# A change to a kernel

A Trainium2 kernel in Tile. Each change is traced through the code before it is run; then its result is given, and at the end why.

## The inputs

From the reference program:

~~~python
kernel_name = 'mk_conv_seq_d2_conv_nchw128_68a323'
~~~

The reference program's inputs, by name, type and shape:

~~~text
x: float32 [4, 128, 128, 128]
L0_conv_ln1_g: float32 [128]
L0_conv_ln1_b: float32 [128]
L0_conv_w_qkv: float32 [128, 384]
L0_conv_w_out: float32 [128, 128]
L0_conv_b_out: float32 [128]
L0_conv_ln2_g: float32 [128]
L0_conv_ln2_b: float32 [128]
L0_conv_w_p0: float32 [128, 256]
L0_conv_b_p0: float32 [256]
L0_conv_dw_k: float32 [256, 1, 5, 5]
L0_conv_bn_g: float32 [256]
L0_conv_bn_b: float32 [256]
L0_conv_w_p2: float32 [256, 128]
L0_conv_b_p2: float32 [128]
L1_conv_w1: float32 [128, 128, 3, 3]
L1_conv_w2: float32 [128, 128, 3, 3]
L1_conv_gamma1: float32 [128]
L1_conv_beta1: float32 [128]
L1_conv_gamma2: float32 [128]
L1_conv_beta2: float32 [128]
~~~

## The kernel

This version passes the check below. Parts that the changes do not touch are left out, as marked.

~~~python
from contextlib import ExitStack, nullcontext
import concourse.bass as bass
import concourse.tile as tile
from concourse import bass_isa, mybir
from concourse.masks import make_identity
from concourse._compat import with_exitstack
F32 = mybir.dt.float32
F8 = mybir.dt.float8e4
AF = mybir.ActivationFunctionType
ALU = mybir.AluOpType
AX = mybir.AxisListType
P = 128
HEADS = 4
HD = P // HEADS
RS = 16
STEP = RS - 2
NR = (P - RS) // STEP + 1
NT = RS * RS
RB = 4
LB = 8
NBLK = P // RB
NU2 = NBLK // 2
QW = P + 2
LN_EPS = 1e-5
BN_EPS = 1e-5
ROUND = 12582912.0
N_TAPS = 25
MAX_SCORE = 64.0
GR = 16
CW = P // 2
KD = 2 * (GR + 4)
NCK = 8
NG = P // GR + 1
UW = 4 * NG * CW - CW
MANUAL = {mybir.EngineType.PE, mybir.EngineType.Activation, mybir.EngineType.DVE, mybir.EngineType.SP}
def row_chunks(start, stop, n=RB):
    return [(r, min(n, stop - r)) for r in range(start, stop, n)]
# ... lines 38 to 65 left out
):
    nc = tc.nc
    B = x.shape[0]
    PSUM = bass.MemoryType.PSUM
    tag = "s" if safe else "f"
    const = ctx.enter_context(tc.tile_pool(name=f"const_{tag}", bufs=1))
    dram = ctx.enter_context(
        tc.tile_pool(name=f"dram_{tag}", bufs=1, space=bass.MemoryType.DRAM)
    )
    xf_d = [dram.tile([P, P * P], F32, name=f"xf_d{b}") for b in range(B)]
    y2_d = [dram.tile([4 * GR, P, NG, CW], F32, name=f"y2_d{b}") for b in range(B - 1)]
    y2_d.append(dram.tile([4 * GR, NG, P, CW], F32, name=f"y2_d{B - 1}"))
    cv_d = [dram.tile([P // GR, 2 * P, GR * P], F32, name=f"cv_d{b}") for b in range(B - 1)]
    cv_d.append(dram.tile([2 * P, GR * P * P // GR], F32, name=f"cv_d{B - 1}"))
    dw_d = [
        dram.tile([NCK, 2, 2 * n, 3 * 8 * 32], F32, name=f"dw_d{m}") for m, n in enumerate((2 * GR, KD - 2 * GR))
    ]
    pad_d = dram.tile([2 * GR + 3, 7, 2 * P], F32, name="pad_d")
    band_d = dram.tile([32, 3, KD, 2 * P], F32, name="band_d")
    c1_d = [dram.tile([P, P * P], F32, name=f"c1_d{b}") for b in range(B - 1)]
    id_d = [dram.tile([P, P * P], F32, name=f"id_d{b}") for b in range(B)]
    vectors, used = const.tile([P, 25], F32, name="vectors"), [0]
    def vector(v, name):
        n = v.shape[0] // P
        t = vectors[:, used[0] : used[0] + n]
        used[0] += n
        nc.sync.dma_start(out=t, in_=v.rearrange("(h p) -> p h", p=P))
        return t
    nc.scalar.preload_act_table_set("natural_log_exp_and_others")
    ident = const.tile([P, P], F32, name="ident")
    make_identity(nc, ident)
    ones = const.tile([P, HD], F32, name="ones")
# ... lines 98 to 101 left out
    wqkv = const.tile([P, 3 * P], F32, name="wqkv")
    nc.sync.dma_start(out=wqkv, in_=w_qkv)
    g1, b1 = vector(ln1_g, "g1"), vector(ln1_b, "b1")
    wo = const.tile([P, P], F32, name="wo")
# ... lines 106 to 108 left out
    wp0 = const.tile([P, 2, P], F32, name="wp0")
    nc.sync.dma_start(out=wp0, in_=w_p0.rearrange("p (h m) -> p h m", h=2))
    bp0 = vector(b_p0, "bp0")
    with (
        tc.tile_pool(name=f"prep_{tag}", bufs=1) as prep,
        tc.tile_pool(name=f"ps_p_{tag}", bufs=1, space=PSUM) as ps_p,
    ):
        center = prep.tile([P, P], F32, name="center")
        nc.vector.tensor_scalar(center, ident, -1.0 / P, None, ALU.add)
        nc.vector.tensor_scalar(wqkv[:, :P], wqkv[:, :P], float(HD) ** -0.5, None, ALU.mult)
        pb = ps_p.tile([P, 8], F32, name="pb")
        nc.tensor.matmul(pb[:, 0:1], wqkv[:, :P], b1, start=True, stop=True)
        nc.vector.tensor_copy(qb, pb[:, 0:1])
        bv = prep.tile([P, 1], F32, name="bv")
# ... lines 123 to 131 left out
        for w in (wqkv, wp0.rearrange("p h m -> p (h m)")):
            n = w.shape[1]
            pw = ps_p.tile([P, 3 * P], F32, name="pw")
# ... lines 135 to 140 left out
    stp = sctx.enter_context(tc.tile_pool(name=f"st0_{tag}", bufs=1))
    st0 = stp.tile([P, NCK, 2, 4, len(units), 6], F32, name="st0")
    mvp = stp.tile([P, 2, NCK * 2 * 4], F32, name="mvp")
    def chunk_stats(k):
        flat = st0[:, k].rearrange("p a j n s -> p (a j) (n s)")
        for m in range(8):
            nc.vector.bn_aggr(mvp[:, :, m // 4 * 4 * NCK + 4 * k + m % 4], flat[:, m, :])
    U = 2 * RB * P
    pixel_units = [(b, k) for b in range(B) for k in range(NU2)]
    lctx, ld, loaded = ctx.enter_context(ExitStack()), [], {}
    def pixels(k):
        return slice(k * U, (k + 1) * U)
    def load(n):
        b, k = pixel_units[n]
        cv = ld[0].tile([P, 2, U], F32, name="cv")
        src, px = (cv_d[b][k // 2], pixels(k % 2)) if b < B - 1 else (cv_d[b], pixels(k))
        nc.sync.dma_start(out=cv, in_=src.rearrange("(h p) n -> p h n", p=P)[:, :, px])
        loaded[n] = [cv]
    def load_xf(n):
        b, k = pixel_units[n]
        xf = ld[0].tile([P, U], F32, name="xfl")
        if b < B - 1:
            nc.sync.dma_start(out=xf, in_=xf_d[b][:, pixels(k)])
        else:
            nc.sync.dma_start(
                out=xf.rearrange("p (g c) -> p g c", c=P),
                in_=xf_d[b].rearrange("p (g r c) -> p g r c", r=GR, c=P)[:, :, k, :],
            )
        loaded[n].append(xf)
    def first_loads():
        for n in range(2):
            load(n)
            load_xf(n)
    with ExitStack() as actx:
        pool = lambda name, bufs, **k: actx.enter_context(
            tc.tile_pool(name=f"{name}_{tag}", bufs=bufs, **k)
# ... lines 177 to 185 left out
        pool = lambda name, bufs: bctx.enter_context(tc.tile_pool(name=f"{name}_{tag}", bufs=bufs))
        xp, yp, sums = pool("xp", 2), pool("yp", 2), pool("sums", 1)
        att, attn_t, attn_v = pool("att", 2 if safe else 4), pool("attn_t", 2), pool("attn_v", 2)
        y2t = [[y2p.tile([P, RB, 2, CW], F32, name=f"y2_{h}{n}") for n in range(2)] for h in range(2)]
        ut_ = [up.tile([P, UW], F32, name=f"u{n}") for n in range(3)]
        wt_ = [up.tile([P, 3, 8, 32], F32, name=f"w{n}") for n in range(3)]
        for w in wt_:
            nc.gpsimd.memset(w, 0.0)
        def turned(ring):
            ring.append(ring.pop(0))
            return ring[-1]
        stores = []
        xb, xr, yr, qs, kr, ob = {}, {}, {}, {}, {}, {}
        def scratch(n):
            return turned(ut_)[:, :n]
        def rows_in(b, g, m, n):
            d = y2_d[b][m : m + n, g] if b == B - 1 else y2_d[b][m : m + n, :, g]
            return d.rearrange("m p x -> p m x")
        def band_matrices():
            held = {}
            def zeros():
                zero = scratch(28 * CW)
                nc.gpsimd.memset(zero, 0.0)
                held["rows"] = rows = scratch(2 * N_TAPS).rearrange("p (h t) -> p h t", h=2)
                nc.sync.dma_start(out=rows, in_=dw_k.rearrange("(h p) o i j -> p h (o i j)", p=P))
                n = (2 * GR + 3) * 7 * 2 * P // P
                nc.sync.dma_start(
                    out=pad_d.rearrange("y x c -> (y x c)").rearrange("(p n) -> p n", p=P),
                    in_=zero[:, :n],
                )
                held["zero"] = zero
            def edge(b, m, n, g):
                nc.gpsimd.dma_start(
                    out=rows_in(b, g, m, n), in_=held["zero"][:, : n * CW].rearrange("p (n x) -> p n x", x=CW)
                )
            def turned_taps():
                held["taps"] = taps = scratch(2 * P)[:N_TAPS]
                pm = ps_m.tile([P, 2, P], F32, name="pm")[:N_TAPS]
                for h in range(2):
                    nc.tensor.transpose(pm[:, h], held["rows"][:, h], ident)
                nc.vector.tensor_copy(taps, pm.rearrange("p h c -> p (h c)"))
            def padded_taps():
                for dy in range(5):
                    nc.sync.dma_start(
                        out=pad_d[GR - 1 + dy, 1:6, :], in_=held["taps"][5 * dy : 5 * dy + 5, :]
                    )
            def by_outputs(ro):
                for eo in range(2):
                    nc.sync.dma_start(
                        out=band_d[2 * ro + eo].rearrange("s (r e) c -> r s (e c)", e=2),
                        in_=bass.AP(
                            pad_d.tensor,
                            pad_d[GR - 1 - ro, 1 - eo, 0:1].offset,
                            [[7 * 2 * P, GR + 4], [4 * P, 3], [1, 4 * P]],
                        ),
                    )
            def load(c, s):
                by_m = scratch(32 * 64)[:KD].rearrange("p (m c) -> p m c", m=32)
                nc.sync.dma_start(
                    out=by_m, in_=band_d[:, s, :, c : c + 64].rearrange("m p c -> p m c")
                )
                held[c, s] = by_m
# ... lines 248 to 269 left out
            def several(*steps):
                def run_all():
                    for s in steps:
                        s()
                return run_all
# ... lines 275 to 282 left out
            for ro in range(GR):
                steps.append(several(*each(edge, edges[ro : ro + 1]), lambda ro=ro: by_outputs(ro)))
            steps += [lambda: None, lambda: load(*pieces[0])]
            def clear():
                for t in ut_:
                    nc.gpsimd.memset(t, 0.0)
            for n, p in enumerate(pieces):
                steps.append(
                    several(lambda p=p: turn(*p, 0), *each(load, pieces[n + 1 : n + 2]))
                )
                steps.append(lambda p=p: turn(*p, 1))
            steps.append(clear)
            return steps
        def quantised(n, w):
            q = const.tile([P, 9, P], F8, name=f"wq{n}")
            ks = const.tile([P, 1], F32, name=f"kscale{n}")
            wq.append(q)
            kscale.append(ks)
            held = {}
            def load():
                held["w"] = scratch(9 * P)
                nc.sync.dma_start(out=held["w"], in_=w)
            def largest():
                am = small.tile([P, 1], F32, name="am", bufs=2)
                nc.vector.tensor_reduce(am, held["w"], AX.X, ALU.max, apply_absolute_value=True)
                held["row"] = row = rowp.tile([4, 256], F32, name="row")
                store(row[0:1, :P].rearrange("a p -> p a"), am)
            def spread():
                row = held["row"]
                held["am"] = dev.tile([P, 256], F32, name="rstd")[:, :P]
                nc.sync.dma_start(out=held["am"], in_=bass.AP(row.tensor, row.offset, [[0, P], [1, P]]))
            def scales():
                alpha = held["alpha"] = small.tile([P, 1], F32, name="alpha", bufs=2)
                nc.vector.tensor_reduce(alpha, held["am"], AX.X, ALU.max)
                nc.vector.tensor_scalar(alpha, alpha, 1e-12, None, ALU.add)
                nc.vector.tensor_scalar(ks, alpha, 1.0 / 105.0, None, ALU.mult)
                held["ra"] = small.tile([P, 1], F32, name="ra", bufs=2)
                nc.vector.reciprocal(held["ra"], alpha)
            def clip():
                nc.vector.tensor_scalar(held["w"], held["w"], held["ra"], 1.0, ALU.mult, ALU.min)
            def widen():
                nc.vector.tensor_scalar(held["w"], held["w"], -1.0, 7.0, ALU.max, ALU.mult)
            def to_int():
                nc.vector.tensor_scalar(held["w"], held["w"], ROUND, None, ALU.add)
            def to_f8():
                nc.vector.tensor_scalar(
                    q.rearrange("p t o -> p (t o)"), held["w"], ROUND, None, ALU.subtract, saturate=False
                )
            def clip_all():
                scales()
                clip()
            return [load, largest, spread, clip_all, widen, to_int, to_f8]
        def selector(room):
            sel = room[:, : 4 * P].rearrange("p (q m) -> p q m", m=P)
            firsts = ident[:, 0:P:32]
            nc.vector.tensor_copy(
                sel, bass.AP(firsts.tensor, firsts.offset, [firsts.ap[0], firsts.ap[1], [0, P]])
            )
            return sel
        def normalise(src, n, sel=None):
            held = {}
            w = n // 4
            def squares():
                held["sq"] = sq = work.tile([P, LB * P], F32, name="sq")
                nc.scalar.activation(sq[:, :n], src(), AF.Square)
            def variance():
                ps = ps_m.tile([P, 2, 256], F32, name="pm")
# ... lines 350 to 355 left out
                held["rstd"] = rstd = dev.tile([P, 256], F32, name="rstd")
# ... lines 357 to 362 left out
            def deviation():
                rstd = held.pop("rstd")[:, :w]
                nc.scalar.activation(rstd, rstd, AF.Ln, bias=eps_t)
                nc.scalar.activation(rstd, rstd, AF.Exp, scale=-0.5)
                if sel is not None:
                    held["rstd"] = rstd
                    return
                held["row"] = row = rowp.tile([4, 256], F32, name="row")
                nc.scalar.dma_start(out=row[:, :w], in_=rstd[0:P:32, :])
            def spread():
                if sel is not None:
                    rstd = held.pop("rstd")
                    held["all"] = [ps_m.tile([P, 2, n // 4], F32, name="pm") for _ in range(2)]
# ... lines 376 to 379 left out
                    held["xn"] = xnp.tile([P, LB * P], F32, name="xn")
                    return
                row = held.pop("row")
                held["xn"] = xn = xnp.tile([P, LB * P], F32, name="xn")
# ... lines 384 to 387 left out
            def scaled():
                xn = held.pop("xn")
                halves = [xn[:, hh * n // 2 : (hh + 1) * n // 2] for hh in range(2)]
                for hh, t in enumerate(halves):
                    by = held["all"][hh].rearrange("p q w -> p (q w)") if sel is not None else t
                    nc.vector.tensor_tensor(t, by, src()[:, hh * n // 2 : (hh + 1) * n // 2], ALU.mult)
                return halves
            return squares, variance, deviation, spread, scaled
        def store(out, in_):
            stores.append((out, in_))
        def flush(n, engine=nc.sync):
            for out, in_ in stores[:n]:
                engine.dma_start(out=out, in_=in_)
            del stores[:n]
        def product(out, w, v):
            for q in range(4):
                m = slice(32 * q, 32 * q + 32)
                nc.tensor.matmul(out[m], w[:, m], v, start=True, stop=True)
        def rows_of(t, r, n):
            return t[:, r : r + n, :].rearrange("p r c -> p (r c)")
        def windows(a, n):
            a = a[:, : n * P]
            return bass.AP(a.tensor, a.offset, [a.ap[0], [STEP, NR], [P, n], [1, RS]])
        def load_rows(pool, name, t, r, n):
            b, i = bands[t]
            xt = pool.tile([P, LB * P], F32, name=name)
            nc.sync.dma_start(
                out=xt[:, : n * P].rearrange("p (r c) -> p r c", c=P),
                in_=x[b, :, i * STEP + r : i * STEP + r + n, :],
            )
            return xt
        def row_blocks(t):
            return row_chunks(0 if bands[t][1] == 0 else 2, RS, LB)
        def load_ahead(t, n):
            if t + 1 < len(bands):
                nxt = row_blocks(t + 1)[n]
                xb[t + 1, nxt[0]] = load_rows(xp, "xt", t + 1, *nxt)
        def ln1_begin(t):
            b, i = bands[t]
            qs[t] = yp.tile([P, RS, P], F32, name="q")
            if i:
                nc.gpsimd.tensor_copy(rows_of(qs[t], 0, 2), rows_of(qs[t - 1], RS - 2, 2))
            for held, name in ((yr, "yr"), (kr, "kr")):
                held[t] = yp.tile([P, NR, RS, RS], F32, name=name)
                if i:
                    nc.gpsimd.tensor_copy(
                        held[t][:, :, 0:2, :], held[t - 1][:, :, RS - 2 :, :]
                    )
        def ln1_chunks(t, sel=None):
            chunks = []
            for at, (r, n) in enumerate(row_blocks(t)):
# ... lines 439 to 442 left out
                def second(r=r, n=n, at=at, held=held, scaled=scaled):
                    held["xn"] = scaled()
                    load_ahead(t, at)
                    for hh in range(2):
                        nc.gpsimd.tensor_copy(
                            yr[t][:, :, r + hh * n // 2 : r + (hh + 1) * n // 2, :],
                            windows(held["xn"][hh], n // 2),
                        )
                def project(m, hh, r=r, n=n // 2, held=held):
                    r = r + hh * n
                    pm = ps_m.tile([P, 512], F32, name="pm")
                    product(pm[:, : n * P], wqkv[:, m * P : (m + 1) * P], held["xn"][hh])
                    if m:
                        nc.scalar.copy(kr[t][:, :, r : r + n, :], windows(pm, n))
                    else:
                        nc.scalar.activation(
                            rows_of(qs[t], r, n), pm[:, : n * P], AF.Identity, bias=qb
                        )
                chunks.append(
                    [squares, variance, deviation, spread, second]
                    + [lambda p=project, m=m, hh=hh: p(m, hh) for hh in range(2) for m in range(2)]
                )
            return chunks
        def post_begin(t):
            b, i = bands[t]
            rows = RS if i == NR - 1 else STEP
            o = ob[t]
            if i:
                nc.gpsimd.tensor_tensor(o[:, 0:2, :], o[:, 0:2, :], ob[t - 1][:, RS - 2 :, :], ALU.add)
                nc.gpsimd.tensor_scalar(o[:, 0:2, :], o[:, 0:2, :], 0.5, 1.0, ALU.mult, ALU.mult)
            seam = o[:, :rows, STEP : STEP * NR].rearrange("p r (j c) -> p r j c", c=STEP)[:, :, :, 0:2]
            nc.gpsimd.tensor_scalar(seam, seam, 0.5, 1.0, ALU.mult, ALU.mult)
        def finished(t):
            return row_chunks(0, RS if bands[t][1] == NR - 1 else STEP, LB)
        def fetch(t, n):
            xr[t, n] = load_rows(rp, "xr", t, *finished(t)[n])
        def post_chunks(t, sel=None):
            b, i = bands[t]
            chunks = []
            for at, (r, n) in enumerate(finished(t)):
# ... lines 483 to 486 left out
                def project(hh, r=r, n=n, at=at, held=held):
                    if hh == 0:
                        held["xf"] = xfp.tile([P, LB * P], F32, name="xf")
                    px = slice(hh * n // 2 * P, (hh + 1) * n // 2 * P)
                    pm = ps_m.tile([P, 512], F32, name="pm")
                    po = pm[:, : n // 2 * P]
                    product(po, wo, rows_of(ob[t], r + hh * n // 2, n // 2))
                    nc.vector.scalar_tensor_tensor(
                        held["xf"][:, px], po, bo, xr[t, at][:, px], ALU.add, ALU.add
                    )
                    if hh:
# ... lines 498 to 501 left out
                def second(held=held, scaled=scaled):
                    held["xn"] = scaled()
                def p0(h, hh, r=r, n=n // 2, held=held):
                    row = i * STEP + r + hh * n
                    pm = ps_m.tile([P, 512], F32, name="pm")
                    product(pm[:, : n * P], wp0[:, h, :], held["xn"][hh])
                    y = y2t[h].pop(0)
                    y2t[h].append(y)
                    nc.scalar.activation(
                        y[:, :n],
# ... lines 512 to 515 left out
                    for a, z in ((0, cut), (cut, n)):
                        if z > a:
# ... lines 518 to 521 left out
                            )
                chunks.append(
                    [lambda p=project: p(0), lambda p=project: p(1), squares, variance, deviation, spread, second]
                    + [lambda p=p0, h=h, hh=hh: p(h, hh) for hh in range(2) for h in range(2)]
                )
            return chunks
        def spread(t):
            halves = [t[64 * half + 1 : 64 * half + 64 : 8] for half in range(2)]
            return t[0:P:2], t[1:P:8], halves
        def weights(wt, k, jj, dma):
            for d, out in zip(dw_d, spread(wt.rearrange("p s c m -> p (s c m)"))):
                dma(out=out, in_=d[k, jj])
        def depthwise(outs, wt, ut, n):
            for j in range(n // 4):
                for s, (a, z) in ((1, (0, CW)), (0, (1, CW)), (2, (0, CW - 1))):
                    for half in range(2):
                        hs = slice(64 * half, 64 * half + 64)
                        for q in range(4):
                            c = 4 * j + q
                            nc.tensor.matmul(
                                outs[half][32 * q : 32 * q + 32, j, :, a:z],
                                wt[hs, s, c, :], ut[hs, :, c, a + s - 1 : z + s - 1],
                                start=(s == 1), stop=(s == 2),
                            )
        def fill(t, b, g0, ng, ch, n, first=True, second=True):
            main, _, halves = spread(t)
            parts = [(0, nc.sync, main)] if first else []
            for a, engine, out in parts + [(h, nc.gpsimd, t) for h, t in enumerate(halves) if second]:
                m, g = out.shape[0], g0 + (out is not main)
                src = y2_d[b][2 * GR * a : 2 * GR * a + m]
                if b == B - 1:
                    engine.dma_start(
                        out=out.rearrange("p g c x -> p g (c x)"),
                        in_=src[:, g : g + ng, ch : ch + n, :].rearrange("m g c x -> m g (c x)"),
                    )
                else:
                    src = src[:, ch : ch + n].rearrange("m c g x -> m (c g x)")
                    engine.dma_start(out=out, in_=src[:, CW * g : CW * g + UW])
        def result_of(b, g0, ng, half, ch, nj):
            if b < B - 1:
                return bass.AP(
                    cv_d[b].tensor, cv_d[b][g0, P * half + ch, 0:1].offset, [[CW, P], [2 * P * GR * P, ng], [1, CW]]
                )
            return bass.AP(
                cv_d[b].tensor, cv_d[b][P * half + ch, g0 * CW : g0 * CW + 1].offset,
                [[NBLK // RB * CW, P], [4 * P * P, nj], [1, ng * CW]],
            )
        def conv_steps(n, ahead=2):
            b, g0, ng = units[n]
            nc_ = min(8, 32 // ng)
            nk = NCK if ng == P // GR else NCK // 2
            tiles = [(k, jj, c) for k in range(nk) for jj in range(2) for c in range(0, 8, nc_)]
            steps, U, W = [], {}, {}
            nj = nc_ // 4
            def load(at):
                k, jj, c = tiles[at]
                if c == 0:
                    W[k, jj] = turned(wt_)
                    weights(W[k, jj], k, jj, nc.sync.dma_start)
                if b < B - 1:
                    t = scratch(UW)
                    U[at] = bass.AP(t.tensor, t.offset, [t.ap[0], [CW, ng], [NG * CW, nc_], [1, CW]])
                    fill(t, b, 0, ng, 16 * k + 8 * jj + c, nc_)
                    return
                ut = scratch(ng * nc_ * CW)
                U[at] = ut = ut.rearrange("p (g c x) -> p g c x", g=ng, c=nc_)
                fill(ut, b, g0, ng, 16 * k + 8 * jj + c, nc_)
            def products(at):
                k, jj, c0 = tiles[at]
                ut, wt = U.pop(at), W[k, jj]
                pc = [ps_m.tile([P, nj, ng, CW], F32, name="pm") for _ in range(2)]
                depthwise(pc, wt[:, :, c0:], ut, nc_)
                for half in range(2):
                    cv = cp.tile([P, nj, ng, CW], F32, name="c")
# ... lines 596 to 604 left out
            def begin():
                for at in range(ahead):
                    load(at)
            steps.append(begin)
            for at in range(len(tiles)):
                def one(at=at):
                    if at + ahead < len(tiles):
                        load(at + ahead)
                    products(at)
                steps.append(one)
            return steps
        def score_banks(at, ng):
            sc = ps_s.tile([P, 2, 2, NT], F32, name=f"sc{at % 2}")
            return [
                sc[:, half].rearrange("p a n -> p (a n)").rearrange("p (j g x) -> p j g x", g=ng, x=CW)
                for half in range(2)
            ]
        def conv_rest(n, pool, next_loads):
            b = B - 1
            whole = [[(NCK // 2 + i // 2, i % 2, c, P // GR) for c in (0, 4)] for i in range(NCK)]
            parts = [[(i // 2, i % 2, 0, P // GR // 2)] for i in range(NCK)]
            groups = whole[:1]
            for i in range(NCK):
                groups += whole[i + 1 : i + 2] + parts[i : i + 1]
            tiles = [item for group in groups for item in group]
            ahead = 6
            U, W = {}, {}
            def load(at, g, m, main=True, halo=True):
                k, jj, c, ng = tiles[at]
                fill(U[at][:, g : g + m], b, P // GR - ng + g, m, 16 * k + 8 * jj + c, 32 // ng, main, halo)
            def begin(at):
                k, jj, c, ng = tiles[at]
                U[at] = turned(us)[:, : 32 * CW].rearrange("p (g c x) -> p g c x", g=ng, c=32 // ng)
                if c == 0:
                    W[k, jj] = turned(ws)
                    weights(W[k, jj], k, jj, nc.gpsimd.dma_start)
            us, ws = list(ut_), list(wt_)
            for n_ in range(ahead - len(us)):
                us.append(pool.tile([P, 32 * CW], F32, name=f"ur{n_}"))
                ws.append(pool.tile([P, 3, 8, 32], F32, name=f"wr{n_}"))
                for t in (us[-1], ws[-1]):
                    nc.gpsimd.memset(t, 0.0)
            for at in range(ahead):
                begin(at)
                load(at, 0, tiles[at][3] - 1, halo=False)
                load(at, 0, tiles[at][3] - 2, main=False)
            def step(at):
                k, jj, c, ng = tiles[at]
                nj = 8 // ng
                pc = score_banks(at, ng)
                depthwise(pc, W[k, jj][:, :, c:], U[at], 4 * nj)
                for half in range(2):
                    cv = pool.tile([P, nj * ng, CW], F32, name="cr", bufs=7)
                    nc.scalar.copy(
                        cv.rearrange("p n x -> p (n x)"), pc[half].rearrange("p j g x -> p (j g x)")
                    )
                    for j in range(2):
                        at_, unit = (2 * jj + c // 4, n - 1 + j) if nj == 1 else (2 * jj + j, n)
                        nc.vector.bn_stats(
                            st0[:, k, half, at_, unit, :], cv[:, 4 * j : 4 * j + 4].rearrange("p n x -> p (n x)")
                        )
                    (nc.sync, nc.scalar)[half].dma_start(
                        out=result_of(b, P // GR - ng, ng, half, 16 * k + 8 * jj + c, nj),
                        in_=cv.rearrange("p (j g) x -> p j (g x)", j=nj),
                    )
            def run_all():
                for at in range(ahead):
                    ng = tiles[at][3]
                    load(at, ng - 1, 1, halo=False)
                    load(at, ng - 2, 2, main=False)
                for at in range(len(tiles)):
                    k, jj, c, ng = tiles[at]
                    step(at)
                    if jj and c == 8 - 32 // ng:
                        chunk_stats(k)
                    if at + ahead < len(tiles):
                        begin(at + ahead)
                        load(at + ahead, 0, tiles[at + ahead][3])
                    if at == len(tiles) - 4:
                        next_loads()
                warm = pool.tile([P, 1], F32, name="warm")
                nc.scalar.activation(warm, eps_t, AF.Gelu)
            return run_all
        def attention(t):
            b, i = bands[t]
            S = {}
            def begin():
                ob[t] = op.tile([P, RS, P], F32, name="ob")
            def queries(j, hs, r=0, n=RS):
                return qs[t][hs, r : r + n, j * STEP : j * STEP + RS]
            def region(src, j):
                return src[t][:, j].rearrange("p r c -> p (r c)")
            def values_in(j):
                two = range(j, min(j + 2, NR))
                pv = ps_m.tile([P, 2, 2, P], F32, name="pm")
                for m in range(len(two)):
                    for c in range(2):
                        product(
                            pv[:, m, c, :], region(yr, j + m)[:, c * P : (c + 1) * P], wqkv[:, 2 * P :]
                        )
                v = attn_v.tile([P, 2, 2, P], F32, name="v")
                nc.scalar.copy(v[:, : len(two)], pv[:, : len(two)])
                for m in range(len(two)):
                    S["v", j + m] = v[:, m]
            def scores(j):
                sc = [ps_s.tile([P, 2, 2, NT], F32, name=f"sc{p}") for p in range(2)]
                for kc in range(2):
                    for h in range(HEADS):
                        hs = slice(h * HD, (h + 1) * HD)
                        nc.tensor.matmul(
                            sc[h // 2][:, h % 2, kc, :].rearrange("p (r c) -> p r c", c=RS),
                            region(kr, j)[hs, kc * P : (kc + 1) * P], queries(j, hs),
                            start=True, stop=True,
                        )
                S["pt", j] = []
                for p in range(2):
                    pt = att.tile([P, 2, 2, NT], F32, name="pt")
                    nc.scalar.activation(pt, sc[p], AF.Exp)
                    S["pt", j].append(pt)
            def halves(j):
                S["sm", j] = []
                for p in range(2):
                    sm = sums.tile([P, 2, NT], F32, name=f"sm{p}")
                    pt = S["pt", j][p]
                    add = nc.vector.tensor_tensor if p else nc.gpsimd.tensor_tensor
                    add(sm, pt[:, :, 0, :], pt[:, :, 1, :], ALU.add)
                    S["sm", j].append(sm)
            def scores_safe(j):
                S["pt", j] = [att.tile([P, 2, 2, NT], F32, name="pt") for p in range(2)]
                qt = attn_t.tile([P, NT], F32, name="rd")
                nc.vector.tensor_copy(
                    qt.rearrange("p (r c) -> p r c", c=RS), queries(j, slice(0, P))
                )
                for h in range(HEADS):
                    hs = slice(h * HD, (h + 1) * HD)
                    sc = ps_s.tile([P, 2, 2, NT], F32, name=f"sc{h % 2}")
# ... lines 741 to 746 left out
                    nmax = small.tile([P, 2], F32, name="nmax")
                    nc.vector.tensor_reduce(nmax, sc[:, 0], AX.X, ALU.max, negate=True)
                    pr = attn_t.tile([P, 2, NT], F32, name="pr")
                    den = small.tile([P, 2], F32, name="den")
# ... lines 751 to 756 left out
                    for c in range(2):
                        nc.gpsimd.tensor_scalar(
                            pr[:, c, :], pr[:, c, :], den[:, c : c + 1], 1.0, ALU.mult, ALU.mult
                        )
# ... lines 761 to 766 left out
            def values(j):
                pt, v = S.pop(("pt", j)), S.pop(("v", j))
                po = ps_o.tile([P, 2, NT], F32, name="po")
                for kc in range(2):
                    for h in range(HEADS):
                        hs = slice(h * HD, (h + 1) * HD)
                        nc.tensor.matmul(
                            po[hs, 0, :], v[:, kc, hs], pt[h // 2][:, h % 2, kc, :],
                            start=(kc == 0), stop=(kc == 1),
                        )
                if not safe:
                    sm = S.pop(("sm", j))
                    for h in range(HEADS):
                        hs = slice(h * HD, (h + 1) * HD)
                        nc.tensor.matmul(
                            po[hs, 1, :], ones, sm[h // 2][:, h % 2, :], start=True, stop=True
                        )
                o, po_ = ob[t], po[:, 0, :].rearrange("p (r c) -> p r c", c=RS)
                new = o[:, :, j * STEP + 2 if j else 0 : j * STEP + RS]
                part = attn_t.tile([P, RS, 2], F32, name="part")
                if safe:
                    nc.vector.tensor_copy(new, po_[:, :, 2 if j else 0 :])
                    if j:
                        nc.vector.tensor_copy(part, po_[:, :, 0:2])
                else:
                    rd = sums.tile([P, NT], F32, name="rd")
                    nc.vector.reciprocal(rd, po[:, 1, :])
                    rd_ = rd.rearrange("p (r c) -> p r c", c=RS)
                    nc.vector.tensor_tensor(new, po_[:, :, 2 if j else 0 :], rd_[:, :, 2 if j else 0 :], ALU.mult)
                    if j:
                        nc.vector.tensor_tensor(part, po_[:, :, 0:2], rd_[:, :, 0:2], ALU.mult)
                if j:
                    seam = o[:, :, j * STEP : j * STEP + 2]
                    nc.gpsimd.tensor_tensor(seam, seam, part, ALU.add)
            begin()
            if safe:
                return scores_safe, lambda j: None, values_in, values
            return scores, halves, values_in, values
        def beside(t, sel=None):
# ... lines 806 to 809 left out
            if t >= 2:
                b, i = bands[t - 2]
                if i == NR - 1 and b < B - 1:
                    todo.extend(conv_steps(b))
                    share[0] = NR
                elif b == B - 1 and i == 4:
                    todo.extend(conv_steps(B - 1))
            fresh = len(todo) > had
# ... lines 818 to 855 left out
        def run(steps):
            for s in steps:
                if s:
                    n = len(stores)
                    s()
                    flush(n)
        T = len(bands)
# ... lines 863 to 872 left out
        wp2 = const.tile([P, 2, P], F32, name="wp2")
# ... lines 874 to 877 left out
        with nullcontext() if safe else tc.manual_schedule(engines=MANUAL):
# ... lines 879 to 883 left out
            for t in range(T):
# ... lines 885 to 888 left out
                for j, side in enumerate(beside(t)):
# ... lines 890 to 893 left out
                    halves(j)
                    if j == 0 and t:
                        post_begin(t - 1)
                    run(side[1])
                    if j % 2 == 0:
                        values_in(j)
                    run(side[2])
                    run(side[3])
                    last = lambda j=j, values=values: values(j)
            last()
            flush(len(stores))
            post_begin(T - 1)
            bctx.close()
            late = actx.enter_context(tc.tile_pool(name=f"late_{tag}", bufs=1, reuse_waits="tile"))
            ld.append(lctx.enter_context(
                tc.tile_pool(name=f"ld_{tag}", bufs=3, side="right", reuse_waits="tile")
            ))
            assert not todo
# ... lines 912 to 915 left out
            run(beside(T, selector(late.tile([P, 4 * P], F32, name="sel"))))
            flush(len(stores))
            rest()
    def affine(mean, var, n, gamma, beta, name):
        rs = const.tile([P, n], F32, name=f"rs{name}")
        nc.vector.tensor_scalar(rs, var, BN_EPS, None, ALU.add)
        nc.gpsimd.tensor_tensor(rs, rs, mhalf[:, :n], ALU.pow)
        scale = const.tile([P, n], F32, name=f"scale{name}")
        nc.vector.tensor_tensor(scale, rs, gamma, ALU.mult)
        shift = const.tile([P, n], F32, name=f"shift{name}")
        nc.vector.tensor_tensor(shift, mean, scale, ALU.mult)
        nc.vector.tensor_tensor(shift, beta, shift, ALU.subtract)
        return scale, shift
    def batchnorm(st, gamma, beta, ks, times, name):
        mv = const.tile([P, 2], F32, name=f"mv{name}")
        ks2 = const.tile([P, 1], F32, name=f"ks2{name}")
        gk = const.tile([P, 2], F32, name=f"gk{name}")
        bt = const.tile([P, 1], F32, name=f"bt{name}")
        at = B * NBLK - 8
        def before():
            nc.vector.tensor_tensor(ks2, ks, ks, ALU.mult)
            for n, sign in enumerate((1.0, -1.0)):
                nc.vector.tensor_scalar(gk[:, n : n + 1], gamma, ks, sign * times, ALU.mult, ALU.mult)
            nc.vector.tensor_scalar(bt, beta, times, None, ALU.mult)
        def most():
            nc.vector.bn_aggr(mv, st[:, :at, :].rearrange("p c s -> p (c s)"))
            half = at * RB * P / 2.0
            for n in range(2):
                e = st[:, at - 1, 3 * n : 3 * n + 3]
                nc.vector.memset(e[:, 0:1], half)
                nc.vector.tensor_copy(e[:, 1:2], mv[:, 0:1])
                nc.vector.tensor_scalar(e[:, 2:3], mv[:, 1:2], half, None, ALU.mult)
        def rest():
            nc.vector.bn_aggr(mv, st[:, at - 1 :, :].rearrange("p c s -> p (c s)"))
            rs = const.tile([P, 1], F32, name=f"rs{name}")
            nc.vector.tensor_scalar(rs, mv[:, 1:2], ks2, BN_EPS, ALU.mult, ALU.add)
            nc.gpsimd.tensor_tensor(rs, rs, mhalf[:, :1], ALU.pow)
            scale = const.tile([P, 2], F32, name=f"scale{name}")
            nc.vector.tensor_scalar(scale, gk, rs, None, ALU.mult)
            shift = const.tile([P, 1], F32, name=f"shift{name}")
            nc.vector.scalar_tensor_tensor(
                shift, mv[:, 0:1], scale[:, 1:2], bt, ALU.mult, ALU.add
            )
            return scale[:, 0:1], shift
        return before, most, rest
    mv0 = const.tile([P, 2, 2], F32, name="mv0")
    with (
        nullcontext() if safe else tc.manual_schedule(engines=MANUAL),
        tc.tile_pool(name=f"bn0_{tag}", bufs=1) as bn0,
        tc.tile_pool(name=f"ps_q_{tag}", bufs=1, space=PSUM) as ps_q,
    ):
        nk = NCK * 2 * 4
        mv = mvp
        sq = bn0.tile([P, nk], F32, name="sqp")
        nc.vector.tensor_tensor(sq, mv[:, 0, :], mv[:, 0, :], ALU.mult)
        nc.vector.tensor_tensor(mv[:, 1, :], mv[:, 1, :], sq, ALU.add)
        all1 = bn0.tile([P, 1], F32, name="all1")
        nc.vector.memset(all1, 1.0 / 32)
        pq = ps_q.tile([P, 2, 2], F32, name="pq")
        ex = bn0.tile([P, 2, nk, 4], F32, name="ex")
# ... lines 976 to 990 left out
        sq0 = bn0.tile([P, 2], F32, name="sq0")
# ... lines 992 to 995 left out
    if not safe:
        with (
            tc.tile_pool(name="prep2", bufs=1) as prep,
            tc.tile_pool(name="ps_p2", bufs=1, space=PSUM) as ps_p,
        ):
            sq = prep.tile([P, 2 * P], F32, name="sq")
            nc.vector.tensor_tensor(sq, wqkv[:, : 2 * P], wqkv[:, : 2 * P], ALU.mult)
            all1 = prep.tile([P, P], F32, name="all1")
            nc.vector.memset(all1, 1.0)
            pn = ps_p.tile([P, 2 * P], F32, name="pn")
            nc.tensor.matmul(pn, all1, sq, start=True, stop=True)
            norm = prep.tile([P, 2 * HEADS], F32, name="norm")
            nc.vector.tensor_reduce(
                norm, pn.rearrange("p (h d) -> p h d", d=HD), AX.X, ALU.add
            )
            mask = prep.tile([P, HEADS], F32, name="mask")
            nc.vector.tensor_reduce(
                mask, ident.rearrange("p (h d) -> p h d", d=HD), AX.X, ALU.add
            )
            qb2 = prep.tile([P, 1], F32, name="qb2")
            nc.vector.tensor_tensor(qb2, qb, qb, ALU.mult)
            nc.vector.tensor_scalar(mask, mask, qb2, None, ALU.mult)
            pq = ps_p.tile([P, HEADS], F32, name="pq")
            nc.tensor.matmul(pq, all1, mask, start=True, stop=True)
            bound = prep.tile([P, HEADS], F32, name="bound")
            nc.vector.tensor_scalar(bound, norm[:, :HEADS], float(P), None, ALU.mult)
            nc.vector.tensor_tensor(bound, pq, bound, ALU.add)
            nc.vector.tensor_tensor(bound, bound, norm[:, HEADS:], ALU.mult)
            top = prep.tile([P, 1], F32, name="top")
# ... lines 1025 to 1028 left out
    st1 = const.tile([P, B * NBLK, 6], F32, name="st1")
    st2 = const.tile([P, B * NBLK, 6], F32, name="st2")
    q1p = ctx.enter_context(tc.tile_pool(name="q1p", bufs=1))
    def padded(pool, name):
        q = pool.tile([P, QW, QW], F8, name=name)
        nc.gpsimd.memset(q[:, 0, :], 0.0)
        nc.gpsimd.memset(q[:, QW - 1, :], 0.0)
        nc.gpsimd.memset(q[:, 1 : QW - 1, 0:1], 0.0)
        nc.gpsimd.memset(q[:, 1 : QW - 1, QW - 1 :], 0.0)
        return q
    units = pixel_units
    convs = units[: -NU2] + [(B - 1, k % NU2) for k in range(1, NU2 + 1)]
    def rows_in(b, k):
        rows = slice(1 + 2 * RB * k, 1 + 2 * RB * (k + 1)) if b < B - 1 else slice(1 + k, 1 + k + P - GR + 1, GR)
        return q1[b][:, rows, 1 : 1 + P]
    def conv3x3(pool, b, k, w):
        pc = pool.tile([P, 2, RB, P], F32, name="pc")
        for h in range(2):
            for t in range(9):
                dy, dx = divmod(t, 3)
                r = dy + ((2 * k + h) * RB if b < B - 1 else k + h * P // 2)
                rows = slice(r, r + RB) if b < B - 1 else slice(r, r + P // 2 - GR + 1, GR)
                nc.tensor.matmul(
                    pc[:, h], w[:, t, :], q1[b][:, rows, dx : dx + P],
                    start=(t == 0), stop=(t == 8),
                )
        return pc.rearrange("p h r c -> p h (r c)")
    def stats_of(st, n, pc):
        for h in range(2):
            nc.vector.bn_stats(st[:, 2 * n + h, :], pc[:, h])
    def to_int(q, a):
        nc.vector.tensor_scalar(
            q, a.rearrange("p (r c) -> p r c", c=P), ROUND, None, ALU.subtract, saturate=False
        )
    c1_s = q1p.tile([P, P * P], F32, name="c1_s")
# ... lines 1064 to 1066 left out
    def gelu_stage():
        with (
            lctx,
            tc.tile_pool(name="bw", bufs=2, reuse_waits="tile") as bw,
            tc.tile_pool(name="ps_b", bufs=2, space=PSUM, reuse_waits="tile") as ps_b,
            tc.tile_pool(name="ps_c", bufs=2, space=PSUM, reuse_waits="tile") as ps_c,
        ):
            stores = []
            def gelus(n):
                for px in (slice(0, U // 2), slice(U // 2, U)) if n == 0 else (slice(0, U),):
                    cv = loaded[n][0][:, :, px]
                    for h in range(2):
                        nc.scalar.activation(
                            cv[:, h], cv[:, h], AF.Gelu, bias=sh0[:, h : h + 1], scale=sc0[:, h : h + 1]
                        )
                    nc.scalar.activation(cv, cv, AF.Gelu)
            def second_projection(n):
                b, k = units[n]
                cv, xf = loaded.pop(n)
                pb = ps_b.tile([P, 2, RB * P], F32, name="pb")
# ... lines 1087 to 1092 left out
                y = bw.tile([P, U], F32, name="y")
                odd_even = lambda t: t.rearrange("p (n e) -> p n e", e=2)
                pb_ = pb.rearrange("p m n -> p (m n)").rearrange("p (r e c) -> p r e c", e=2, c=P // 2)
                for e in range(2):
                    nc.vector.scalar_tensor_tensor(
                        odd_even(y)[:, :, e], pb_[:, :, e, :] if b < B - 1 else pb[:, e], bp2,
                        odd_even(xf)[:, :, e], ALU.add, ALU.add,
                    )
                a = bw.tile([P, U], F32, name="a")
                nc.gpsimd.tensor_scalar(a, y, 1.0, 0.0, ALU.min, ALU.max)
                stores.append((id_d[b][:, pixels(k)], y))
                return a
            def quantise(n, a):
                b, k = units[n]
                nc.vector.tensor_scalar(a, a, 15.0, ROUND, ALU.mult, ALU.add)
                to_int(rows_in(b, k), a)
            def keep(b, k, pc):
                c = c1_s[:, pixels(k)] if b == B - 1 else bw.tile([P, U], F32, name="c1")
                nc.scalar.copy(c, pc.rearrange("p h n -> p (h n)"))
                if b < B - 1:
                    stores.append((c1_d[b][:, pixels(k)], c))
            gelus(0)
            before1()
# ... lines 1116 to 1139 left out
    def last_stages():
        with (
            tc.tile_pool(name="fp", bufs=3, reuse_waits="tile") as fp,
            tc.tile_pool(name="zp", bufs=4, reuse_waits="tile") as zp,
            tc.tile_pool(name="idp", bufs=8, reuse_waits="tile") as idp,
            tc.tile_pool(name="ps_d", bufs=4, space=PSUM, reuse_waits="tile") as ps_d,
        ):
# ... lines 1147 to 1151 left out
            def load_first(n):
                b, k = units[n]
                if b == B - 1:
                    firsts[n] = c1_s[:, pixels(k)]
                else:
                    firsts[n] = fp.tile([P, U], F32, name="c1l")
                    nc.sync.dma_start(out=firsts[n], in_=c1_d[b][:, pixels(k)])
            def load_id(at):
                b, k = units[order[at]]
                idt[at] = idp.tile([P, U], F32, name="idt")
                nc.sync.dma_start(out=idt[at], in_=id_d[b][:, pixels(k)])
# ... lines 1163 to 1192 left out
            for at, n in enumerate(order):
                b, k = units[n]
                pc = conv3x3(ps_d, b, k, wq[1]).rearrange("p h n -> p (h n)") if b < B - 1 else c1_s[:, pixels(k)]
                z = zp.tile([P, U], F32, name="z")
# ... lines 1197 to 1212 left out
def conv_seq_kernel(tc: tile.TileContext, *args: bass.AP):
    nc = tc.nc
    with tc.tile_pool(name="flag", bufs=1) as fp:
        flag = fp.tile([1, 1], mybir.dt.int32, name="flag")
        layers(tc, False, flag, *args)
        large = nc.values_load(flag[0:1, 0:1])
        with tc.If(large > 0):
            layers(tc, True, flag, *args)
_INS = [
# ... lines 1222 to 1226 left out
def kernel(**inputs):
# ... lines 1228 to 1234 left out
    for name in _INS:
# ... lines 1236 to 1241 left out
        args.append(nc.dram_tensor(f"in_{name}_dram", a.shape, _mybir.dt.from_np(a.dtype), kind="ExternalInput").ap())
    args.append(nc.dram_tensor("out_0_dram", tuple(inputs["x"].shape), _mybir.dt.float32, kind="ExternalOutput").ap())
# ... lines 1244 to 1248 left out
~~~

## The check

Each version is built for the chip and then run in the instruction-level simulator with its race detector on. The run must end, and the outputs must be finite and agree with the reference within bounds. A version can fail by a data race, a semaphore race, a deadlock, NaN or inf, wrong values, a read of memory that it has not written, or a refusal by the build. The simulator fills memory that was never written with NaN and refuses most reads of bytes that still belong to an earlier tile. Tile gives a tile its slot at its first write; tiles of one tag take their slots in the order in which the code first writes them, while other ready work may be reordered; a deadlock over slots is found when the kernel is built.

## Change 1, to the kernel above

~~~diff
--- before.py
+++ after.py
@@ -463,15 +463,15 @@
                     + [lambda p=project, m=m, hh=hh: p(m, hh) for hh in range(2) for m in range(2)]
                 )
             return chunks
-        def post_begin(t):
+        def post_begin(t, engine=nc.gpsimd):
             b, i = bands[t]
             rows = RS if i == NR - 1 else STEP
             o = ob[t]
             if i:
-                nc.gpsimd.tensor_tensor(o[:, 0:2, :], o[:, 0:2, :], ob[t - 1][:, RS - 2 :, :], ALU.add)
-                nc.gpsimd.tensor_scalar(o[:, 0:2, :], o[:, 0:2, :], 0.5, 1.0, ALU.mult, ALU.mult)
+                engine.tensor_tensor(o[:, 0:2, :], o[:, 0:2, :], ob[t - 1][:, RS - 2 :, :], ALU.add)
+                engine.tensor_scalar(o[:, 0:2, :], o[:, 0:2, :], 0.5, 1.0, ALU.mult, ALU.mult)
             seam = o[:, :rows, STEP : STEP * NR].rearrange("p r (j c) -> p r j c", c=STEP)[:, :, :, 0:2]
-            nc.gpsimd.tensor_scalar(seam, seam, 0.5, 1.0, ALU.mult, ALU.mult)
+            engine.tensor_scalar(seam, seam, 0.5, 1.0, ALU.mult, ALU.mult)
         def finished(t):
             return row_chunks(0, RS if bands[t][1] == NR - 1 else STEP, LB)
         def fetch(t, n):
@@ -627,7 +627,7 @@
             for i in range(NCK):
                 groups += whole[i + 1 : i + 2] + parts[i : i + 1]
             tiles = [item for group in groups for item in group]
-            ahead = 6
+            ahead = 7
             U, W = {}, {}
             def load(at, g, m, main=True, halo=True):
                 k, jj, c, ng = tiles[at]
@@ -639,12 +639,14 @@
                     W[k, jj] = turned(ws)
                     weights(W[k, jj], k, jj, nc.gpsimd.dma_start)
             us, ws = list(ut_), list(wt_)
-            for n_ in range(ahead - len(us)):
-                us.append(pool.tile([P, 32 * CW], F32, name=f"ur{n_}"))
-                ws.append(pool.tile([P, 3, 8, 32], F32, name=f"wr{n_}"))
-                for t in (us[-1], ws[-1]):
-                    nc.gpsimd.memset(t, 0.0)
+            us += [pool.tile([P, 32 * CW], F32, name=f"ur{n_}") for n_ in range(3)]
+            us.append(op.tile([P, RS, P], F32, name="ob").rearrange("p r c -> p (r c)"))
+            ws += [pool.tile([P, 3, 8, 32], F32, name=f"wr{n_}") for n_ in range(3)]
             for at in range(ahead):
+                if at >= len(ut_):
+                    nc.gpsimd.memset(us[0], 0.0)
+                if tiles[at][2] == 0 and len(W) >= len(wt_):
+                    nc.gpsimd.memset(ws[0], 0.0)
                 begin(at)
                 load(at, 0, tiles[at][3] - 1, halo=False)
                 load(at, 0, tiles[at][3] - 2, main=False)
@@ -902,7 +904,7 @@
                     last = lambda j=j, values=values: values(j)
             last()
             flush(len(stores))
-            post_begin(T - 1)
+            post_begin(T - 1, nc.vector)
             bctx.close()
             late = actx.enter_context(tc.tile_pool(name=f"late_{tag}", bufs=1, reuse_waits="tile"))
             ld.append(lctx.enter_context(
~~~

### Trace

1. The diff, in order.
 - `post_begin(t, engine=nc.gpsimd)`: three elementwise calls on `ob[t]` and `ob[t - 1]` go through `engine`.
 - `ahead = 6` becomes `7` in `conv_rest`: prologue depth and the refill offset.
 - Ring building: `us` gets three `ur` tiles plus one `ob` tile from `op`; `ws` gets three `wr` tiles. The memsets at creation are gone.
 - The prologue loop gains two conditional memsets, on `us[0]` and `ws[0]`.
 - The last `post_begin(T - 1, nc.vector)` runs on VectorE.

2. VectorE `post_begin`. Operands are F32 SBUF slices on all 128 partitions: `o[:, 0:2, :]`, `ob[t - 1][:, RS - 2 :, :]` and the seam view, which has three free dims after the partition dim. ADD and MULT with immediates are used on this engine elsewhere. Both tensor inputs start at partition 0, so the start-quadrant hazard that the Trainium skill describes on its VectorE page does not arise. The default stays `nc.gpsimd` for the calls in the main loop. Is the seam multiply ordered after the gpsimd seam adds of `values`? Both name slices of the tile `ob[t]`, and Tile tracks dependencies per tile access. Legal and ordered.

3. The new `ob` tile. Shape [128, 16, 128] flattens to 2048 columns, and `begin` slices `[:, : 32 * CW]` = 32·64 = 2048, so the shape fits exactly. Is a slot available? `ob[T - 1]` is still needed by the closing post work. `ob[T - 2]` has its last printed read in `post_begin(T - 1)`, which comes before. That function needs two live `ob` tiles, so the pool gives at least two slots; its declaration is left out. The first write of the new tile is a gpsimd memset that waits for the VectorE read. The printed lines show no cycle.

4. Does `op` outlive `bctx.close()`? Its declaration is in left-out lines, but the closing `run(beside(T, ...))` comes after the close, and `post_chunks` reads `ob[t]` in `project`. The order of the call to `conv_rest` is left out too (lines 912 to 915); only `rest()` is printed. Nothing printed points to a fault here.

5. The tile list. `P // GR` = 8, so whole entries have ng 8 and parts have ng 4. Tiles as (k, jj, c, ng):
 - 0 (4,0,0,8), 1 (4,0,4,8), 2 (4,1,0,8), 3 (4,1,4,8), 4 (0,0,0,4),
 - 5 (5,0,0,8), 6 (5,0,4,8), 7 (0,1,0,4), 8 (5,1,0,8), 9 (5,1,4,8), 10 (1,0,0,4), 11 (6,0,0,8).
 - In all 16 + 8 = 24 tiles.

6. Ring `us` by hand. It starts as [u, u, u, ur0, ur1, ur2, ob]. `turned` pops index 0, appends it and returns it, so `us[0]` before `begin(at)` is the tile that `begin` takes. At 0, 1, 2 it takes the old `ut_` tiles without a memset; `clear` zeroes those after the band work, and later scratch use writes finite data through `fill`. At 3, 4, 5 the memset hits ur0, ur1, ur2; at 6 it hits the `ob` tile. All seven are covered, because seven trips serve seven tiles. That half closes with `if at >= len(ut_):`.

7. Ring `ws` by hand. It starts as [wt, wt, wt, wr0, wr1, wr2], six tiles. `begin` turns it only when c == 0.
 - at 0: len(W) = 0, takes the first wt. at 2: len 1, the second. at 4: len 2, the third.
 - at 5: c = 0 and len(W) = 3 ≥ 3, so `nc.gpsimd.memset(ws[0], 0.0)` clears wr0, and `begin(5)` takes it.
 - at 1, 3, 6: c = 4, no turn and no memset.
 The prologue ends with four weights tiles handed out and the ring at [wr1, wr2, wt, wt, wt, wr0]. So wr1 and wr2 have had no memset.

8. Who writes wr1 and wr2 later? In `run_all`, after `step(0)`, `begin(at + ahead)` is `begin(7)`: tile 7 has c = 0, so it takes wr1. After `step(1)`, `begin(8)` takes wr2. There is no memset in `run_all` and none inside `begin`. The only write is `weights(W[k, jj], k, jj, nc.gpsimd.dma_start)`.

9. Does that DMA fill the whole tile? `zip(dw_d, spread(...))` pairs two DRAM tiles with the first two results of `spread`: `t[0:P:2]`, 64 partitions, and `t[1:P:8]`, 16 partitions. The row counts agree: `dw_d` holds 2·32 = 64 and 2·(40 − 32) = 16 rows. Together that is 80 of 128 partitions. Partitions 3, 5, 7, 11, 13, 15 and so on, 48 in all, get no write. The passing code gave them zeros through the removed `for t in (us[-1], ws[-1])` loop.

10. Are those partitions read? `step(7)` calls `depthwise(pc, W[k, jj][:, :, c:], U[at], 4 * nj)`, whose matmul takes `wt[hs, s, c, :]` with `hs` = `slice(0, 64)` or `slice(64, 128)`. Every partition of each half is in the contraction, 3, 5 and 7 among them. The moving operand is zero there, but a stationary NaN times zero is NaN, and the read itself is of bytes this tile has not written. The first failing read is the first matmul of `step(7)`.

11. What lies in those bytes? wr1 is a tile of the pool passed to `conv_rest` (its argument is in a left-out line). A slot is given at first write, and here that is the partial weights DMA. The remaining bytes either belong to an earlier tile, such as a closed scratch pool's, which the simulator refuses to read, or were never written and hold NaN. Both are reads of memory that the tile's own code did not write.

12. Reuse distance with `ahead` 7. A data tile is reused after `step(at)` by `begin(at + 7)`, the same tile of seven, so its reads precede. For weights, `begin(10)` after `step(3)` takes the first wt, last read by tile 1; `begin(14)` after `step(7)` takes wr0, last read by tile 6; `begin(16)` after `step(9)` takes wr1, last read by tile 7. At the tail, `begin(23)` follows `step(16)`. No early overwrite. Pool growth is nil: three `ur` and three `wr` as before.

13. Ranking. Slot, engine and ring-depth questions closed on printed lines. The uninitialised partitions of wr1, and of wr2 at tile 8, are certain on every schedule, since no instruction anywhere writes them. The forecast is a failure at tile 7 of `conv_rest`, a read of unwritten or foreign bytes, with NaN only as its later consequence.

Verdict before the run: it reads memory that it has not written, or goes out of bounds (chance of passing: 3 in 100).

### Result

The version read memory that it had not written, or went out of bounds.

~~~text
RuntimeError: Attempt to read data for sbuf tensor wr1_28398 (id: 3125) accessed memory that's potentially conflicting with
  - yr_25712 (line 431, id: 2866)
~~~

## Trying a fix

Steps 7 to 11 found it: `wr1_28398` (id 3125) is the fourth `ws` buffer's successor, first written only by the partial weights DMA, and `yr_25712` (line 431, id 2866) is the earlier tile left beneath. `wr2` needs zeros too, before `run_all` takes either.

~~~diff
--- before.py
+++ after.py
@@ -651,4 +651,6 @@
                 load(at, 0, tiles[at][3] - 1, halo=False)
                 load(at, 0, tiles[at][3] - 2, main=False)
+            for t in ws[: len(ws) - len(W)]:
+                nc.gpsimd.memset(t, 0.0)
             def step(at):
                 k, jj, c, ng = tiles[at]
~~~

After the prologue, `len(ws) - len(W)` is 6 - 4 = 2, and the front of the ring is `wr1`, `wr2`: both become fully written before `begin(7)` and `begin(8)`. The handed-out tiles are untouched, and no space is added. The remaining risk is the added `ob` tile, whose pool and slot count are left out, or another late fault hidden by this read; the ring distances hold for all 24 tiles. Chance of passing: 85 in 100.

The patched version passed the check.

The run confirms that clearing `wr1` and `wr2` after the prologue removes the refused read, and that no second fault shows in the check; the patched version was not run on a chip. The patch cures the fault: both tiles are written whole before `run_all` hands them out. It adds two memsets and takes back no part of the change. The concern about the `ob` tile rested on left-out lines and did not come true here.

## Why change 1 failed

The deciding rule is that most reads of a tile, a matmul's read of its weights among them, may take only bytes that have been written through that tile. It comes from the stated check: most reads of bytes of an earlier tile are refused. Before the change, the loop over `(us[-1], ws[-1])` cleared each extra ring tile at creation, so a DMA into 80 partitions was enough afterwards. The guarded memset in the prologue covers only tiles handed out there.

On a chip (not run), old `yr` values would multiply the moving operand's rows there. Harm depends on whether those rows are zero, which left-out ordering of `clear` and `quantised` decides, so it is unclear.

The trace in hindsight. The forecast of the trace was right. Steps 7 to 9 decided it, and they hold. Step 10's "The moving operand is zero there" and step 6's "writes finite data through `fill`" rest on left-out ordering: `quantised` also loads through `scratch`, over all 128 partitions of a ring tile's first `9 * P` columns. Steps 3 and 4 rest on left-out pool declarations and call order, so step 13 goes too far where it says that the slot question closed on printed lines. The result settles step 11's doubt for `wr1`: the bytes conflicted with an earlier tile, not merely never-written memory. The second place the trace named, `wr2` at tile 8, is cleared in the patched version by the same loop.

To carry over. When a clearing loop is moved into a prologue guarded by use, count which ring entries the prologue actually hands out; any entry first used later needs its own clear if its own writes leave bytes that a later instruction reads.
